# A change to a kernel

A Trainium2 kernel in Tile. Each change is traced through the code before it is run; then its result is given, and at the end why.

## The inputs

From the reference program:

~~~python
kernel_name = 'mk_gnn_preln_d4_gnn_r16_1c521f'
~~~

The reference program's inputs, by name, type and shape:

~~~text
x: float32 [3125, 256]
src: int32 [103125]
dst: int32 [103125]
edge_attr_18: float32 [103125, 18]
edge_attr_64: float32 [103125, 64]
edge_type_8: int32 [103125]
edge_weight: float32 [103125]
L0_gnn_Wqkv: float32 [256, 512]
L0_gnn_bqkv: float32 [512]
L0_gnn_Wk_rpe: float32 [18, 128]
L0_gnn_bk_rpe: float32 [128]
L0_gnn_Wq_rpe: float32 [18, 128]
L0_gnn_bq_rpe: float32 [128]
L1_gnn_Wq: float32 [256, 256]
L1_gnn_bq: float32 [256]
L1_gnn_Wk: float32 [256, 256]
L1_gnn_bk: float32 [256]
L1_gnn_Wv: float32 [256, 256]
L1_gnn_bv: float32 [256]
L1_gnn_We: float32 [64, 32]
L1_gnn_be: float32 [32]
L1_gnn_Wo: float32 [256, 256]
L1_gnn_bo: float32 [256]
L1_gnn_ln1_g: float32 [256]
L1_gnn_ln1_b: float32 [256]
L1_gnn_ln2_g: float32 [256]
L1_gnn_ln2_b: float32 [256]
L1_gnn_W1: float32 [256, 1024]
L1_gnn_b1: float32 [1024]
L1_gnn_W2: float32 [1024, 256]
L1_gnn_b2: float32 [256]
L1_gnn_alpha: float32 [1]
L1_gnn_beta: float32 [1]
L2_gnn_weight: float32 [8, 256, 256]
L2_gnn_gamma: float32 [256]
L2_gnn_beta: float32 [256]
L3_gnn_W: float32 [256, 256]
L3_gnn_attn_l: float32 [4, 64]
L3_gnn_attn_r: float32 [4, 64]
L3_gnn_bias: float32 [256]
~~~

## The kernel

This version passes the check below. Parts that the changes do not touch are left out, as marked.

~~~python
import numpy as np
import concourse.bacc as bacc
import concourse.bass as bass
import concourse.tile as tile
from concourse import mybir
from concourse.bass_utils import run_bass_kernel_spmd
F32 = mybir.dt.float32
F32R = mybir.dt.float32r
BF16 = mybir.dt.bfloat16
I32 = mybir.dt.int32
I16 = mybir.dt.int16
AF = mybir.ActivationFunctionType
OP = mybir.AluOpType
AX = mybir.AxisListType
PSUM = bass.MemoryType.PSUM
DRAM = bass.MemoryType.DRAM
N, E, D = 3125, 103125, 256
NB, B = 125, 25
CT = 34
CAP = 128 * CT
EP = E + CAP
HT = 806
BIG = 1.0e30
EW = 128 * 840
RW = 400
def run(steps):
    while True:
        try:
            next(steps)
        except StopIteration as e:
            return e.value
class Active:
    def __init__(self):
        self.steps = []
    def add(self, steps, first=False):
        self.steps.insert(0 if first else len(self.steps), steps)
    def advance(self):
        for a in list(self.steps):
            if next(a, 0) is not None:
                self.steps.remove(a)
class Gnn:
    def __init__(self, tc, I, O):
        self.tc, self.nc, self.I, self.O = tc, tc.nc, I, O
# ... lines 44 to 47 left out
    def rstd(self, pool, mv, P=NB, tag=""):
# ... lines 49 to 54 left out
        yield from self.pause(3)
# ... lines 56 to 58 left out
    def pause(self, n):
        for _ in range(n):
            yield
# ... lines 62 to 72 left out
    def transpose(self, pool, ps, x, name, gb=None, tag="tp"):
# ... lines 74 to 77 left out
        yield from self.pause(2)
# ... lines 79 to 101 left out
    def bcast_row(self, t, src):
        P, n = t.shape
        self.nc.sync.dma_start(t, bass.AP(tensor=src.tensor, offset=src.offset, ap=[[0, P], [1, n]]))
# ... lines 105 to 111 left out
    def run(self, upto=4):
        tc, nc = self.tc, self.nc
        with self.pool("const", 1) as self.c, self.pool("dram", 1, DRAM) as self.d:
            self.constants()
            self.memory()
            with (self.pool("pa", 1) as a, self.pool("pw", 2) as w, self.pool("tl", 3) as l,
                  self.pool("pps", 1, PSUM) as ps, self.pool("pp", 2, PSUM) as pp):
                self.prologue(a, w, ps)
                self.l0_tables(a, l, pp)
            flag = nc.values_load(self.flag[0:1, 0:1], min_val=0, max_val=1)
            with tc.If(flag > 0) as cmp:
                self.general()
            with cmp.Else():
                self.l0_edges()
                self.l0_attend()
                if upto > 1:
                    self.l1()
                if upto > 2:
                    self.l2()
                if upto > 3:
                    self.l3()
                else:
                    self.nc.sync.dma_start(self.O["out"], (self.X1, self.X2, self.X3)[upto - 1])
    def constants(self):
# ... lines 136 to 156 left out
        self.rp_dst = c.tile([1, B + 1], I32, name="rp_dst")
# ... lines 158 to 161 left out
    def memory(self):
        d = self.d
        self.T0kv = d.tile([N, 2, 384], F32, name="T0kv")
        self.T0q = d.tile([N, 3, 128], BF16, name="T0q")
        self.R = d.tile([EP, RW], F32, name="R")
        self.EAS = d.tile([2, 19, EW], F32, name="EAS")
# ... lines 168 to 193 left out
    def offset(self, row, b, eng=None):
        eng = eng or self.nc.sync
        if len(self.behind) > 1 and eng is self.nc.sync:
            with self.tc.issue_after(self.behind[-2].ins):
                return eng.value_load(row[0:1, b:b + 1], min_val=0, max_val=E)
        return eng.value_load(row[0:1, b:b + 1], min_val=0, max_val=E)
# ... lines 200 to 203 left out
    def prologue(self, a, w, ps):
        tc, nc, I = self.tc, self.nc, self.I
# ... lines 206 to 228 left out
        nc.vector.tensor_copy(self.rp_dst, pr)
# ... lines 230 to 232 left out
        for b in range(B):
            eng = nc.sync if b % 2 else nc.scalar
            win = bass.ds(self.offset(self.rp_dst, b, eng), CAP)
# ... lines 236 to 239 left out
        eas = [self.EAS[k].rearrange(flat).rearrange("(p c) -> p c", p=128) for k in range(2)]
        n = 19 * EW // 128 // 8
        for j in range(8):
# ... lines 243 to 246 left out
            for k in range(2):
                nc.gpsimd.dma_start(eas[k][:, j * n:(j + 1) * n], y[:, k].bitcast(F32))
# ... lines 249 to 291 left out
        for k, rp, bd in ((1, self.rp_dst, self.BD), (2, self.rp_src, self.BS)):
            cn = a.tile([1, B], F32, name="cn%d" % k)
            nc.vector.tensor_sub(cn, rp[:, 1:], rp[:, :B])
            nc.vector.tensor_scalar(cn, cn, CAP + 0.5, 0.0, op0=OP.is_gt, op1=OP.add,
# ... lines 296 to 321 left out
        for t in range(CT):
            nc.scalar.dma_start(self.R[E + t * 128:E + (t + 1) * 128], z)
# ... lines 324 to 348 left out
            q = a.tile([CT, B, 128], BF16, name=nm)
            for b0 in range(0, B, 4):
                n = min(4, B - b0)
                p = ps.tile([CT, 4, 128], F32, name="pr")
                for i in range(n):
                    nc.tensor.transpose(p[:, i], t[:, b0 + i], self.ident)
                nc.scalar.copy(q[:, b0:b0 + n], p[:, :n])
            nc.sync.dma_start(r.rearrange("b t p -> t b p"), q)
    def l0_tables(self, a, l, pp):
        nc, I = self.nc, self.I
        w0 = a.tile([128, 2, 512], F32, name="w0")
        self.load_w(w0, I["L0_gnn_Wqkv"])
        b0 = a.tile([1, 512], F32, name="b0")
        nc.sync.dma_start(b0, I["L0_gnn_bqkv"].rearrange("(o n) -> o n", o=1))
        for b in range(B):
            sl = slice(b * NB, (b + 1) * NB)
            x = l.tile([NB, D], F32, name="x")
            nc.sync.dma_start(x, I["x"][sl])
            h = l.tile([NB, D], F32, name="h")
            run(self.norm(l, x, h, AF.Relu))
            hT = run(self.transpose(l, pp, h, "hT"))
            p = pp.tile([NB, 512], F32, name="p")
            nc.tensor.matmul(p, lhsT=self.ones[0:1, :NB], rhs=b0, start=True, stop=False)
            for k in range(2):
                nc.tensor.matmul(p, lhsT=hT[:, k], rhs=w0[:, k], start=False, stop=k == 1)
            kv2 = l.tile([NB, 2, 384], F32R, name="kv2")
            self.split(kv2, p[:, 128:])
            q3 = l.tile([NB, 3, 128], BF16, name="q3")
            self.split3(l, q3, p[:, :128], 8.0 ** -0.5)
            nc.sync.dma_start(self.T0kv[sl], kv2.bitcast(F32))
            nc.scalar.dma_start(self.T0q[sl], q3)
    def rows_of(self, pool, rows, b, t0, t1, name, bufs=None):
        r = pool.tile([NB, (t1 - t0) * 128], BF16, name=name, bufs=bufs)
        self.nc.sync.dma_start(r, bass.AP(tensor=rows.tensor, offset=rows.offset + (b * CT + t0) * 128,
                                          ap=[[0, NB], [1, (t1 - t0) * 128]]))
        return r
    def onehot_edges(self, eng, o, ids, t0, t1):
        n = t1 - t0
        eng.tensor_tensor(
            o, ids[:, t0:t1, None].to_broadcast([128, n, NB]),
            self.iota_f[:, None, :NB].to_broadcast([128, n, NB]), op=OP.is_equal)
        return o
    def onehot_act(self, pool, neg, t0, t1, name):
        nc = self.nc
        o = pool.tile([128, t1 - t0, NB], F32, name=name)
        for t in range(t0, t1):
            nc.scalar.activation(o[:, t - t0], self.iota_f[:, :NB], AF.Abs, bias=neg[:, t:t + 1])
        nc.scalar.activation(o, o, AF.Relu, bias=self.ones[:, 0:1], scale=-1.0)
        return o
    def l0_edges(self):
        tc, nc, I = self.tc, self.nc, self.I
        G = CT // 2
        with (self.pool("e0", 1) as c, self.pool("ew", 2) as w, self.pool("er", 3) as w3,
              self.pool("erow", 9) as rw, self.pool("eps", 2, PSUM) as ps, self.pool("eps1", 1, PSUM) as ps1,
              tc.manual_schedule()):
            rpe = c.tile([19, 256], F32, name="rpe")
            nc.sync.dma_start(rpe, I["rpe"])
            rp2 = c.tile([128, 2, 256], F32R, name="rp2")
            zr = c.tile([128, 512], F32, name="zr")
            nc.vector.memset(zr, 0.0)
            nc.vector.tensor_copy(rp2.rearrange("p k n -> p (k n)"), zr)
            nc.vector.tensor_copy(rp2[0:19, 0], rpe)
            nc.vector.tensor_copy(rp2[32:51, 0], rpe)
            nc.vector.tensor_sub(rp2[0:19, 1], rpe, rp2[0:19, 0].bitcast(F32))
            nc.vector.tensor_sub(rp2[32:51, 1], rpe, rp2[0:19, 0].bitcast(F32))
            eas = [c.tile([128, CAP], F32R, name="eas%d" % i) for i in range(2)]
            for e in eas:
                nc.vector.tensor_copy(e.rearrange("p (a n) -> p a n", n=256),
                                      zr[:, None, :256].to_broadcast([128, 17, 256]))
            e64 = [c.tile([65, CAP], F32, name="e64%d" % i) for i in range(2)]
            We = c.tile([65, 32], F32, name="We")
            nc.sync.dma_start(We, I["We"])
            keep = c.tile([128, B, CT + 1], F32, name="keep")
            nc.vector.memset(keep, 1.0)
            nc.vector.memset(keep[:, :, 0], 0.0)
            mask = c.tile([128, 128], BF16, name="mask")
            nc.vector.tensor_scalar(mask, self.iota_f, self.iota_p, -2.0, op0=OP.is_le, op1=OP.mult)
            nit = c.tile([128, NB, CT], BF16, name="nit")
            nc.gpsimd.iota(nit, pattern=[[1, NB], [0, CT]], base=0, channel_multiplier=0,
                           allow_small_or_imprecise_dtypes=True)
# ... lines 429 to 451 stand in the diff
                    h = slice(i * CAP // 2, (i + 1) * CAP // 2)
                    nc.vector.tensor_scalar(ohl[:, h], ohl[:, h], self.iota_p[:NB], None, op0=OP.is_equal)
                    yield
                oh = w.tile([128, B, CT], BF16, name="oh")
                nc.vector.tensor_tensor(oh, hi[:, b, None].to_broadcast([128, B, CT]), nit[:, :B], op=OP.is_equal)
                yield
                m2 = m2s[b] = c.tile([128, 2, CT, B], F32, name="m2")
                active.add(earlier(b, oh))
                ol = c.tile([128, NB, CT], BF16, name="ol")
                for i in range(5):
                    h = slice(i * B, (i + 1) * B)
                    nc.vector.tensor_tensor(ol[:, h], lo[:, b, None].to_broadcast([128, B, CT]), nit[:, h],
                                            op=OP.is_equal)
                    yield
                Xn = c.tile([NB, B, CT + 1], F32, name="Xn")
                for g in range(2):
                    p = ps1.tile([128, 17, B], F32, name="sm", bufs=2)
                    for u in range(17):
                        t = g * 17 + u
                        nc.tensor.matmul(p[:NB, u], lhsT=ol[:, :, t], rhs=oh[:, :, t], start=True, stop=True)
                        if u % 6 == 5:
                            yield
                    yield from self.pause(2)
                    nc.scalar.copy(Xn[:, :, 1 + g * 17:18 + g * 17].rearrange("p h t -> p t h"), p[:NB])
                nc.vector.tensor_copy(Xn[:, :, 0], Xs[b - 1][:, :, CT] if b else self.S0)
                yield
                X = Xs[b] = w.tile([NB, B, CT + 1], F32, name="X")
                f = "p h t -> p (h t)"
                nc.vector.tensor_tensor_scan(X.rearrange(f), keep[:NB].rearrange(f), Xn.rearrange(f), 0.0,
                                             op0=OP.mult, op1=OP.add)
                yield from self.pause(2)
                Xp = w.tile([NB, 2, B, CT + 1], BF16, name="Xs")
                nc.scalar.copy(Xp[:, 0], X)
                yield from self.pause(2)
                nc.vector.tensor_sub(Xp[:, 1], X, Xp[:, 0])
                yield from self.pause(2)
                for g in range(2):
                    p = ps1.tile([128, 17, B], F32, name="sm", bufs=2)
                    for u in range(17):
                        t = g * 17 + u
                        o = ohl[:, t * 128:(t + 1) * 128]
                        for k in range(2):
                            nc.tensor.matmul(p[:, u], lhsT=o, rhs=Xp[:, k, :, t], start=k == 0, stop=k == 1)
                        if u % 3 == 2:
                            yield
                    yield from self.pause(1)
# ... lines 498 to 504 stand in the diff
                rk = w.tile([128, 2, CT], F32, name="rk")
                for k in range(2):
                    nc.vector.reduce_sum(rk[:, k], m2[:, k], axis=AX.X)
                    yield
                nc.vector.tensor_add(rk[:, 0], rk[:, 0], rk[:, 1])
                yield
                poss[b] = w.tile([128, CT], I32, name="pos")
                nc.vector.tensor_add(poss[b], rk[:, 0], bad[:, b])
            def earlier(b, oh):
                ohl, m2 = ohls[b], m2s[b]
                last = None
                for t0 in range(0, CT, 4):
                    n = min(4, CT - t0)
                    p = ps1.tile([128, 4, 128], F32, name="eq")
                    for i in range(n):
                        o = ohl[:, (t0 + i) * 128:(t0 + i + 1) * 128]
                        nc.tensor.matmul(p[:, i], lhsT=o, rhs=o, start=True, stop=False)
                        nc.tensor.matmul(p[:, i], lhsT=self.identb, rhs=mask, start=False, stop=True)
                    yield
                    yield
                    if last:
                        nc.vector.tensor_mul(*last)
                    m = w3.tile([128, 4, 128], BF16, name="m")
                    nc.scalar.activation(m[:, :n], p[:, :n], AF.Relu)
                    yield
                    yield
                    q = ps1.tile([128, 17, B], F32, name="sm", bufs=2)
                    for i in range(n):
                        nc.tensor.matmul(q[:, i], lhsT=m[:, i], rhs=oh[:, :, t0 + i], start=True, stop=True)
                    last = (m2[:, 0, t0:t0 + n], q[:, :n], oh[:, :, t0:t0 + n].rearrange("p h t -> p t h"))
                yield
                yield
# ... lines 537 to 543 stand in the diff
                    p = ps1.tile([128, 4, 32], F32, name="ep")
                    for i in range(n):
                        nc.tensor.matmul(p[:, i], lhsT=e64[b % 2][:, t0 + i::CT], rhs=We, start=True, stop=True)
                    yield from self.pause(3)
                    nc.scalar.copy(ep[:, t0:t0 + n], p[:, :n])
                    yield from self.pause(2)
                nc.sync.dma_start(self.EPD[b], ep)
            def onehot(k, part):
                b, g = divmod(k, G)
                if g % 4 == 0:
                    n = min(8, CT - 2 * g) * 128
                    if part == 0:
                        hot[k] = self.rows_of(w3, self.DLR, b, 2 * g, 2 * g + n // 128, "ohr", 4)
                    else:
                        oht = w3.tile([NB, n], F32R, name="oht")
                        nc.vector.tensor_scalar(oht, hot[k], self.iota_p[:NB], None, op0=OP.is_equal)
                        hot[k] = oht
            def project(k, u, part):
                b, g = divmod(k, G)
                if u == 0 and part == 0:
                    ps_[k] = ps.tile([128, 2, 512], F32, name="p")
                p, t = ps_[k], 2 * g + u
                if part == 0:
                    for h in range(2):
                        nc.tensor.matmul(p[:, u, 0:256], lhsT=eas[b % 2][:, t::CT], rhs=rp2[:, h], start=h == 0,
                                         stop=False, skip_group_check=True)
                else:
                    i = t % 8 * 128
                    for h in range(2):
                        nc.tensor.matmul(p[:, u, 128:512], lhsT=hot[k - g % 4][:, i:i + 128], rhs=kvs[b][:, h],
                                         start=False, stop=h == 1, skip_group_check=True)
            def row(k, part):
                if part == 0:
                    rows[k] = [rw.tile([128, 2, RW], F32, name="row")]
                    nc.scalar.copy(rows[k][0][:, :, 0:384], ps_[k][:, :, 128:512])
                elif part == 1:
                    rows[k].append(w.tile([128, 2, 128], F32, name="qk"))
                    nc.vector.tensor_mul(rows[k][1], ps_.pop(k)[:, :, 0:128], rows[k][0][:, :, 0:128])
                else:
                    nc.vector.reduce_sum(rows[k][0][:, :, 384:400],
                                         rows[k][1].rearrange("p t (h d) -> p t h d", h=16), axis=AX.X)
            def scatter(k, u):
                b, g = divmod(k, G)
                t = 2 * g + u
                i = nc.gpsimd.indirect_dma_start(
                    out=self.R, out_offset=bass.IndirectOffsetOnAxis(ap=poss[b][:, t:t + 1], axis=0),
                    in_=rows[k][0][:, u], in_offset=None, bounds_check=E - 1, oob_is_err=False)
# ... lines 591 to 605 stand in the diff
                    if i == 0:
                        if 0 <= k + 9 < K:
                            onehot(k + 9, 0)
                    if i == 1 and 0 <= k + 4 < K:
                        onehot(k + 4, 1)
                    if 0 <= k + 2 < K:
                        for j in range(i * 4 // 3, (i + 1) * 4 // 3):
                            project(k + 2, j // 2, j % 2)
                    if 0 <= k + 1 - (i == 0) < K:
                        row(k + 1 - (i == 0), (i + 2) % 3)
                    if 0 <= k and i < 2:
                        scatter(k, i)
                    active.advance()
                k += 1
    def seg_masks(self, w, ps, ids, H):
        nc = self.nc
        d = w.tile([128, CT + 1], F32, name="d")
        nc.vector.memset(d[:, 0:CT + 1:CT], -BIG)
        dt = w.tile([128, CT - 1], F32, name="dt")
        nc.vector.tensor_tensor(dt, ids[:, 1:], ids[:, :-1], op=OP.not_equal)
        yield
        nc.vector.tensor_scalar_mul(d[:, 1:CT], dt, -BIG)
        yield
        nf = w.tile([128, H, CT], F32, name="nf")
        nc.scalar.copy(nf, d[:, None, 0:CT].to_broadcast([128, H, CT]))
        nb = w.tile([128, H, CT], F32, name="nb")
        nc.scalar.copy(nb, d[:, None, 1:CT + 1].to_broadcast([128, H, CT]))
        p = ps.tile([H, 2, 128], F32, name="sp")
        nc.tensor.transpose(p[:, 0], ids[:, 0:1].to_broadcast([128, H]), self.ident)
        nc.tensor.transpose(p[:, 1], ids[:, CT - 1:CT].to_broadcast([128, H]), self.ident)
        yield from self.pause(3)
        si = w.tile([H, 128, 2], F32, name="si")
        nc.scalar.copy(si, p.rearrange("h k p -> h p k"))
        si = si.rearrange("h p k -> h (p k)")
        yield from self.pause(3)
        e = w.tile([H, 257], F32, name="e")
        nc.vector.memset(e[:, 0:257:256], -BIG)
        et = w.tile([H, 255], F32, name="et")
        nc.vector.tensor_tensor(et, si[:, 1:], si[:, :-1], op=OP.not_equal)
        yield
        nc.vector.tensor_scalar_mul(e[:, 1:256], et, -BIG)
        return nf, nb, e
    def seg_shift(self, w, ps, sc, masks, H):
        nc = self.nc
        nf, nb, e = masks
        def scan(name, neg, x, back, shape):
            o = w.tile(shape, F32, name=name)
            f = "p a b -> p (a b)"
            of, nf_, xf = ((t.rearrange(f) if len(t.shape) == 3 else t) for t in (o, neg, x))
            if back:
                of, nf_, xf = of[:, ::-1], nf_[:, ::-1], xf[:, ::-1]
            nc.vector.tensor_tensor_scan(of, nf_, xf, -BIG, op0=OP.add, op1=OP.max)
            return o
        s3 = [128, H, CT]
        F = scan("F", nf, sc, False, s3)
        yield
        G = scan("G", nb, F, True, s3)
        yield
        p = ps.tile([H, 2, 128], F32, name="sp")
        nc.tensor.transpose(p[:, 0], G[:, :, 0], self.ident)
        nc.tensor.transpose(p[:, 1], G[:, :, CT - 1], self.ident)
        yield from self.pause(3)
        q = w.tile([H, 128, 2], F32, name="q2")
        nc.scalar.copy(q, p.rearrange("h k p -> h p k"))
        yield from self.pause(3)
        F2 = scan("F2", e[:, 0:256], q, False, [H, 256])
        yield
        G2 = scan("G2", e[:, 1:257], F2, True, [H, 256])
        yield
        g2 = G2.rearrange("h (p k) -> h k p", k=2)
        r = ps.tile([128, 2, H], F32, name="sp")
        for k in range(2):
            nc.tensor.transpose(r[:, k], g2[:, k], self.ident[:H, :H])
        yield from self.pause(3)
        nc.scalar.copy(G[:, :, 0:CT:CT - 1], r.rearrange("p k h -> p h k"))
        yield
        F = scan("F", nf, G, False, s3)
        yield
        G = scan("G", nb, F, True, s3)
        yield
        nc.vector.tensor_sub(sc, sc, G)
    def l0_attend(self):
        tc, nc, I = self.tc, self.nc, self.I
# ... lines 689 to 691 left out
        with (self.pool("a1", 1) as a1, self.pool("aw", 2) as w, self.pool("ao", 4) as ohp,
# ... lines 693 to 699 left out
            blocks, ks, vs, hot, qs, ms, masks, active = {}, {}, {}, {}, {}, {}, {}, Active()
            def load(k):
                b, g = divmod(k, G)
                if g == 0:
                    v = nc.sync.value_load(self.rp_src[0:1, b:b + 1], min_val=0, max_val=E)
                    q = w.tile([NB, 3, 128], BF16, name="q", bufs=3)
                    nc.sync.dma_start(q, self.T0q[b * NB:(b + 1) * NB])
                    blocks[b] = [self.R[bass.ds(v, CAP)].rearrange("(p t) c -> p t c", p=128), q]
                win = blocks[b][0][:, GS[g][0]:GS[g][1]]
                n = GS[g][1] - GS[g][0]
                ks[k] = kp.tile([128, n, 128], F32, name="k")
                nc.sync.dma_start(ks[k], win[:, :, 0:128])
                vs[k] = vp.tile([128, n, 272], F32, name="v")
                nc.sync.dma_start(vs[k], win[:, :, 128:RW])
            def onehot(k, part):
                b, g = divmod(k, G)
                t0, t1 = GS[g]
                if part == 0:
                    far = w.tile([NB, t1 - t0, 128], F32, name="far")
                    nc.scalar.activation(far, ic[:, t0:t1], AF.Abs, bias=nmid[:, b:b + 1])
                    hot[k] = far
                else:
                    oht = w.tile([NB, t1 - t0, 128], BF16, name="oht", bufs=3)
                    nc.vector.tensor_scalar(oht, hot[k], self.half[:, b:b + 1], None, op0=OP.is_le)
                    hot[k] = oht
            def expand(k, u):
# ... lines 726 to 731 left out
                if u < t1 - t0:
                    q, pi = blocks[b][1:3]
                    nc.tensor.matmul(pi[:, t0 + u:t0 + u + 1], lhsT=hot[k][:, u], rhs=self.next[:NB],
                                     start=True, stop=True)
                    for h in range(3):
                        nc.tensor.matmul(qs[k][:, u], lhsT=hot[k][:, u], rhs=q[:, h], start=h == 0, stop=h == 2)
            def score(k, part):
# ... lines 739 to 744 left out
                elif part == 1:
# ... lines 746 to 753 left out
            def before(b):
                yield
                pi = blocks[b][2]
                ids = w.tile([128, CT], F32, name="ids", bufs=3)
                nc.vector.tensor_scalar_add(ids, pi, -1.0)
# ... lines 759 to 761 left out
                m = yield from self.seg_masks(sg, ps, ids, 16)
                masks[b] = m, ids, neg
            def rest(b):
                sc = blocks.pop(b)[-1]
                m, ids, neg = masks.pop(b)
# ... lines 767 to 771 left out
                def early(g, u):
# ... lines 773 to 777 left out
                    if g in OTHER:
                        if u == 2:
                            self.onehot_edges(nc.vector, ohs[g], ids, t0, t1)
# ... lines 781 to 789 left out
                def add(g, u):
                    t = GS[g][0] + u
                    if t == 0:
                        agg.append(ps.tile([NB, 272], F32, name="agg"))
                    if t < GS[g][1]:
                        nc.tensor.matmul(agg[0], lhsT=ohs[g][:, u], rhs=vs[b * G + g][:, u], start=t == 0,
                                         stop=t == CT - 1)
# ... lines 797 to 807 left out
                active.add(self.l0_finish(f, ps, agg[0], slice(b * NB, (b + 1) * NB), x))
            k = -6
            while k < K or active.steps:
                if k == 0:
                    self.l1_weights(a1)
                if 0 <= k + 5 < K:
                    load(k + 5)
                for i in range(5):
# ... lines 816 to 825 left out
                    if i == 4:
                        if (k + 2) % G == G - 1 and 0 <= k + 2 < K:
                            active.add(before((k + 2) // G))
                        if 0 < k <= K:
                            score(k - 1, 2)
                            if k % G == 0:
                                active.add(rest(k // G - 1), True)
                    active.advance()
                for d in (hot, vs):
                    d.pop(k + 2 if d is hot else k - 19, None)
                k += 1
    def l1_weights(self, pool):
        nc, I = self.nc, self.I
# ... lines 839 to 844 left out
    def l0_finish(self, w, ps, agg, sl, x=None):
        nc, I = self.nc, self.I
# ... lines 847 to 868 left out
        yield from self.pause(2)
        gT = yield from self.transpose(w, ps, g, "gT", self.ln1)
        yield from self.pause(2)
        p = ps.tile([NB, 512], F32, name="fp")
        yield from self.project(p, gT, self.w1, 256, 768)
        yield from self.pause(3)
        kv = w.tile([NB, 2, 264], F32, name="kv")
        nc.gpsimd.memset(kv[:, 0, 256:264], 0.0)
        nc.vector.tensor_add(kv[:, :, 0:256], p.rearrange("p (k n) -> p k n", k=2),
                             self.b1[:, 256:].rearrange("p (k n) -> p k n", k=2))
        yield
        nc.sync.dma_start(self.T1kv[sl], kv.rearrange("p k n -> p (k n)")[:, 0:520])
        p = ps.tile([NB, 512], F32, name="fp")
        yield from self.project(p[:, :256], gT, self.w1, 0, 256)
        yield from self.pause(2)
# ... lines 884 to 890 left out
        yield from self.pause(2)
        nc.vector.tensor_sub(q2[:, 1], y, q2[:, 0].bitcast(F32))
        nc.sync.dma_start(self.T1q[sl], q2.bitcast(F32))
    def l1(self):
        tc, nc, I = self.tc, self.nc, self.I
# ... lines 896 to 899 left out
        with (self.pool("b1", 1) as a1, self.pool("bw", 2) as w, self.pool("bo", 5) as ohp,
# ... lines 901 to 905 left out
            blocks, hot, qs = {}, {}, {}
            def slot(k):
                return 2 * k % M, L - 2 - 2 * k // M % (L - 1)
            def load(b):
                ew = w.tile([128, CT], F32, name="ew", bufs=3)
                nc.sync.dma_start(ew, self.ewD[:, b])
                ids = w.tile([128, CT], F32, name="ids", bufs=3)
                nc.sync.dma_start(ids, self.dlD[:, b])
                q = w.tile([NB, 2, D], F32R, name="q")
                nc.sync.dma_start(q.bitcast(F32), self.T1q[b * NB:(b + 1) * NB])
                ep = w.tile([128, CT, 32], F32, name="ep")
                nc.sync.dma_start(ep, self.EPD[b])
                neg = w.tile([128, CT], F32, name="neg")
                sc = w.tile([128, 8, CT], F32, name="sc")
                blocks[b] = ew, ids, q, ep, neg, sc
            def gather(k, u):
                m0, l0 = slot(k)
                b, g = divmod(k, G)
                nc.gpsimd.indirect_dma_start(
                    out=flat[:, m0 + u, l0 * 264:l0 * 264 + 520], out_offset=None, in_=self.T1kv,
                    in_offset=bass.IndirectOffsetOnAxis(ap=src[:, b, 2 * g + u:2 * g + u + 1], axis=0))
            def onehot(k):
                hot[k // 2] = self.rows_of(w, self.DLR, 0, 2 * k, min(2 * k + 4, B * CT), "ohr")
            def expand(k):
                b, g = divmod(k, G)
                if k % 2 == 0:
                    r = hot.pop(k // 2)
                    oht = w.tile(list(r.shape), F32R, name="oht")
                    nc.vector.tensor_scalar(oht, r, self.iota_p[:NB], None, op0=OP.is_equal)
                    hot["now"] = oht
                p = pq.tile([128, 2, D], F32, name="p")
                q = blocks[b][2]
                for u in range(2):
                    i = (k % 2 * 2 + u) * 128
                    for h in range(2):
                        nc.tensor.matmul(p[:, u], lhsT=hot["now"][:, i:i + 128], rhs=q[:, h], start=h == 0, stop=h == 1)
                qs[k] = p
            def score(k, part):
# ... lines 944 to 951 left out
                elif part == 1:
# ... lines 953 to 955 left out
            def before(b):
                ids, neg = blocks[b][1], blocks[b][4]
                nc.vector.tensor_scalar_mul(neg, ids, -1.0)
                masks[b] = yield from self.seg_masks(sg, ps, ids, 8)
            def rest(b):
                ew, ids, _, _, neg, sc = blocks.pop(b)
# ... lines 962 to 977 left out
                def add(g):
                    v, oh = vs.pop(g), ohs.pop(g)
                    for u in range(2):
                        nc.tensor.matmul(agg, lhsT=oh[:, u], rhs=v[:, u], start=g + u == 0, stop=g == G - 1 and u == 1)
# ... lines 982 to 991 left out
                active.add(finish(agg, b))
            def finish(agg, b):
                sl = slice(b * NB, (b + 1) * NB)
                yield from self.pause(2)
                x = yield from self.l1_finish(f, ps, agg, sl, min(WAIT, 1 + 8 * (B - 1 - b)))
                active.add(self.l2_table(f, ps, sl, x))
            K = B * G
            masks, active = {}, Active()
            k = -6
            while k < K or active.steps:
                if k == 0:
                    self.l1_finish_weights(a1)
                if k == -6:
                    load(0)
                elif (k + 10) % G == 0 and 0 < (k + 10) // G < B:
                    load((k + 10) // G)
                if 0 <= k + 6 < K and k % 2 == 0:
                    onehot(k + 6)
                for u in range(2):
# ... lines 1011 to 1016 left out
                    active.advance()
                if 0 <= k - 1 < K:
                    score(k - 1, 2)
                    if k % G == 0:
                        active.add(rest(k // G - 1), True)
                    elif k % G == G - 10:
                        active.add(before(k // G))
                active.advance()
                k += 1
    def l1_finish_weights(self, pool):
        nc, I = self.nc, self.I
# ... lines 1028 to 1046 left out
    def l1_finish(self, w, ps, agg, sl, wait=1):
# ... lines 1048 to 1057 left out
        yield from self.pause(wait)
# ... lines 1059 to 1066 left out
        yield from self.pause(4)
# ... lines 1068 to 1098 left out
        yield from self.pause(3)
# ... lines 1100 to 1107 left out
    def l2_table(self, w, ps, sl, x):
# ... lines 1109 to 1111 left out
        yield from self.pause(2)
# ... lines 1113 to 1115 left out
        for j in range(4):
# ... lines 1117 to 1120 left out
            yield from self.pause(2)
# ... lines 1122 to 1124 left out
    def l2(self):
        tc, nc, I = self.tc, self.nc, self.I
        with (self.pool("c1", 1) as a1, self.pool("cg", 24) as gp, self.pool("coh", 3) as ohp,
# ... lines 1128 to 1130 left out
            for b in range(B):
                sl = slice(b * NB, (b + 1) * NB)
                agg = ps.tile([NB, D], F32, name="agg")
                for t in range(CT):
# ... lines 1135 to 1138 left out
                    nc.gpsimd.indirect_dma_start(
                        out=r, out_offset=None, in_=self.T2,
                        in_offset=bass.IndirectOffsetOnAxis(ap=ix[:, b, t:t + 1], axis=0))
# ... lines 1142 to 1146 left out
    def l2_finish(self, a1, w, ps, pq):
        nc, I = self.nc, self.I
# ... lines 1149 to 1163 left out
        for k in range(2):
            mv = w.tile([128, 2], F32, name="mv2")
            nc.vector.bn_aggr(mv, st[:, k].rearrange("p b s -> p (b s)"))
            rs, nm = run(self.rstd(w, mv, 128))
# ... lines 1168 to 1178 left out
        for b in range(B):
# ... lines 1180 to 1188 left out
            run(self.norm(w, x, h, AF.Relu))
            hT = run(self.transpose(w, ps, h, "hT"))
            p = ps.tile([NB, D], F32, name="agg")
            run(self.project(p, hT, wf, 0, D))
# ... lines 1193 to 1206 left out
    def l3(self):
        tc, nc, I = self.tc, self.nc, self.I
        with (self.pool("d1", 1) as a1, self.pool("dg", 3) as gp, self.pool("do", 4) as ohp,
# ... lines 1210 to 1213 left out
            for b in range(B):
# ... lines 1215 to 1219 left out
                ids = dl[:, b]
                f = gp.tile([128, CT, 260], F32, name="f")
                p = ps.tile([128, CT, 4], F32, name="p")
                for t in range(CT):
                    nc.gpsimd.indirect_dma_start(
                        out=f[:, t], out_offset=None, in_=self.T3,
                        in_offset=bass.IndirectOffsetOnAxis(ap=src[:, b, t:t + 1], axis=0))
# ... lines 1227 to 1233 left out
                run(self.seg_shift(w, ps, sc, run(self.seg_masks(w, ps, ids, 4)), 4))
                nc.scalar.activation(f[:, :, D:260], sc.rearrange("p h t -> p t h"), AF.Exp)
                agg = ps.tile([NB, 260], F32, name="agg")
                for t0 in range(0, CT, 2):
                    oh = ohp.tile([128, 2, NB], F32, name="oh")
                    self.onehot_edges(nc.vector, oh, ids, t0, t0 + 2)
# ... lines 1240 to 1244 left out
                run(self.l3_finish(w, ps, agg, sl))
# ... lines 1246 to 1260 left out
    def general(self):
        tc, nc, I = self.tc, self.nc, self.I
# ... lines 1263 to 1271 left out
        for H, dv, bounds, tile_, finish, weights in (
# ... lines 1273 to 1276 left out
            with (self.pool("g1", 1) as c, self.pool("gw", 1) as w, self.pool("gf", 1) as f,
# ... lines 1278 to 1282 left out
                with tc.For_i(0, B, 1) as b:
                    sl = bass.ds(b * NB, NB)
# ... lines 1285 to 1307 left out
                    if finish:
                        run(finish(f, ps, acc, sl))
# ... lines 1310 to 1327 left out
    def g_bounds(self, c, bounds, b):
        nc = self.nc
        t = c.tile([1, 2], I32, name="bd")
        nc.sync.dma_start(t, bounds[bass.ds(b, 1)])
        return tuple(nc.values_load(t[0:1, k:k + 1], min_val=0, max_val=HT) for k in range(2))
    def g_base(self, w, b):
        t = w.tile([128, 1], F32, name="base")
        self.nc.sync.dma_start(t, self.BASE[bass.ds(b, 1)].rearrange("o p -> p o"))
        return t
    def g_ints(self, w, k, j, name):
        t = w.tile([128, 1], I32, name=name)
        self.nc.sync.dma_start(t, self.I["meta"][bass.ds(j * 128, 128), k:k + 1])
        return t
    def g_ids(self, w, b, j):
        di = self.g_ints(w, 1, j, "di")
        ids = w.tile([128, 1], F32, name="ids")
        self.nc.vector.tensor_sub(ids, di, self.g_base(w, b))
        return ids
# ... lines 1346 to 1351 left out
    def g_onehot(self, w, ps, ids):
        oh = w.tile([128, NB], F32, name="oh")
        self.nc.vector.tensor_scalar(oh, self.iota_f[:, :NB], ids, None, op0=OP.is_equal)
        return oh, self.g_transpose(w, ps, oh, NB, F32, "oht")
    def g_expand(self, w, ps, oht, table, b, n, parts, dt, name):
# ... lines 1357 to 1360 left out
        nc.sync.dma_start(x.bitcast(F32) if dt == F32R else x, table[bass.ds(b * NB, NB)])
# ... lines 1362 to 1365 left out
    def g_l0_edges(self, w, ps, b, j, S):
        nc = self.nc
        ids = self.g_ids(w, b, j)
        bad = w.tile([128, 1], F32, name="bad")
        nc.vector.tensor_scalar(bad, ids, 0.0, None, op0=OP.is_lt)
        nc.vector.scalar_tensor_tensor(bad, ids, NB - 0.5, bad, op0=OP.is_gt, op1=OP.add)
# ... lines 1372 to 1402 left out
        nc.sync.dma_start(ea, self.I["ea18"][:, bass.ds(j * 128, 128)])
# ... lines 1404 to 1407 left out
        oh, oht = self.g_onehot(w, ps, ids)
        kv = self.g_expand(w, ps, oht, self.T0kv, b, 384, 2, F32R, "kv")
        qp = w.tile([128, 128], F32, name="qp")
        nc.vector.tensor_copy(qp, row[:, 0:128])
        nc.vector.tensor_add(row[:, 0:128], row[:, 128:256], kv[:, 0:128])
        nc.vector.tensor_copy(row[:, 128:384], kv[:, 128:384])
        nc.vector.tensor_mul(qp, qp, row[:, 0:128])
        nc.vector.reduce_sum(row[:, 384:400], qp.rearrange("p (h d) -> p h d", h=16), axis=AX.X)
        nc.gpsimd.indirect_dma_start(
            out=self.R, out_offset=bass.IndirectOffsetOnAxis(ap=pos[:, 0:1], axis=0),
            in_=row, in_offset=None, bounds_check=E - 1, oob_is_err=False)
    def g_l0_tile(self, w, ps, b, j):
        nc = self.nc
        r = w.tile([128, RW], F32, name="r")
        nc.sync.dma_start(r, self.R[bass.ds(j * 128, 128)])
        sp = w.tile([NB, 2], F32, name="sp")
        nc.sync.dma_start(sp, self.SPAN[bass.ds(b, 1)].rearrange("o p k -> (o p) k"))
        fi = w.tile([NB, 1], F32, name="fi")
        nc.sync.dma_start(fi, self.FIRST[bass.ds(j, 1)].to_broadcast([NB, 1]))
# ... lines 1427 to 1442 left out
    def g_gather(self, w, table, ix, n, width):
        t = w.tile([128, width], F32, name="gat")
        self.nc.gpsimd.indirect_dma_start(out=t[:, 0:n], out_offset=None, in_=table,
                                          in_offset=bass.IndirectOffsetOnAxis(ap=ix, axis=0))
        return t
    def g_l1_tile(self, w, ps, b, j):
        nc = self.nc
        ids = self.g_ids(w, b, j)
        kv = self.g_gather(w, self.T1kv, self.g_ints(w, 0, j, "si"), 520, 528)
        ea = w.tile([65, 128], F32, name="ea")
        nc.sync.dma_start(ea, self.I["ea64"][:, bass.ds(j * 128, 128)])
        ew = w.tile([128, 1], F32, name="ew")
        nc.sync.dma_start(ew, self.I["ew"][bass.ds(j * 128, 128)].rearrange("(p o) -> p o", o=1))
        ep = ps.tile([128, 32], F32, name="a")
        nc.tensor.matmul(ep, lhsT=ea, rhs=self.We, start=True, stop=True)
        oh, oht = self.g_onehot(w, ps, ids)
        q = self.g_expand(w, ps, oht, self.T1q, b, D, 2, F32R, "q")
        k3 = kv[:, 0:D].rearrange("p (h d) -> p h d", h=8)
        nc.vector.tensor_add(k3, k3, ep[:, None].to_broadcast([128, 8, 32]))
        nc.vector.tensor_mul(kv[:, 0:D], kv[:, 0:D], q)
# ... lines 1463 to 1465 left out
        return sc, kv[:, 264:528], oh, oht
# ... lines 1467 to 1469 left out
    def g_l2_tile(self, w, ps, b, j):
        nc = self.nc
        ids = self.g_ids(w, b, j)
# ... lines 1473 to 1475 left out
        return self.g_gather(w, self.T2, ix, D, D), self.g_onehot(w, ps, ids)[0]
    def g_l3_tile(self, w, ps, b, j):
        nc = self.nc
        ids = self.g_ids(w, b, j)
        f = self.g_gather(w, self.T3, self.g_ints(w, 0, j, "si"), 260, 260)
        oh, oht = self.g_onehot(w, ps, ids)
# ... lines 1482 to 1500 left out
def host(inputs):
    a = {k: np.asarray(v) for k, v in inputs.items()}
    def edges(x, fill):
        return np.concatenate([x, np.full((CAP,) + x.shape[1:], fill, x.dtype)])
    def cols(x):
        x = np.concatenate([x.T, np.ones((1, E), x.dtype)])
        return np.ascontiguousarray(np.concatenate([x, np.zeros((x.shape[0], EW - E), x.dtype)], 1))
    r = {"x": a["x"],
# ... lines 1509 to 1511 left out
         "ea18": cols(a["edge_attr_18"]), "ea64": cols(a["edge_attr_64"]),
# ... lines 1513 to 1521 left out
def kernel(**inputs):
    arrays = host(inputs)
    nc = bacc.Bacc("TRN2", target_bir_lowering=False, num_devices=1)
    I = {k: nc.dram_tensor(k, v.shape, mybir.dt.from_np(v.dtype), kind="ExternalInput").ap()
         for k, v in arrays.items()}
    O = {"out": nc.dram_tensor("out", (N, D), F32, kind="ExternalOutput").ap()}
    with tile.TileContext(nc) as tc:
        Gnn(tc, I, O).run()
    return run_bass_kernel_spmd(nc, [arrays], core_ids=[0]).results[0]["out"]
~~~

## The check

Each version is built for the chip and then run in the instruction-level simulator with its race detector on. The run must end, and the outputs must be finite and agree with the reference within bounds. A version can fail by a data race, a semaphore race, a deadlock, NaN or inf, wrong values, a read of memory that it has not written, or a refusal by the build. The simulator fills memory that was never written with NaN and refuses most reads of bytes that still belong to an earlier tile. Tile gives a tile its slot at its first write; tiles of one tag take their slots in the order in which the code first writes them, while other ready work may be reordered; a deadlock over slots is found when the kernel is built. The race detector takes semaphore waits and drains, with what follows from them, as order. Queue order serves between TensorE's matmuls and transposes, except in the row-tile case below; on another engine it does not order a compute instruction's write after an earlier compute instruction's read, whatever the distance. It also counts as data races, when nothing orders them, two engines on one PSUM bank and 32-partition quadrant, reads included; two matmuls from different row tiles of one tiling mode into one bank and quadrant; and two Pool instructions in which different Q7 cores both read or both write the same 16 partitions, the cores being counted from each operand's start partition. A wait on an engine's compute instruction covers its earlier compute instructions. Most reads of SBUF or PSUM bytes last written under another tensor's name are refused, padding included.

## Change 1, to the kernel above

~~~diff
--- before.py
+++ after.py
@@ -429,23 +429,28 @@
             lo = self.keep(c, self.loD, BF16, "lo")
             hi = self.keep(c, self.hiD, BF16, "hi")
             bad = self.keep(c, self.badD, F32, "bad")
-            kvs, ohls, poss, Xs, hot, ps_, rows, m2s, wins, active = {}, {}, {}, {}, {}, {}, {}, {}, {}, Active()
+            kvs, ohls, poss, Xs, hot, ps_, rows, m2s, active = {}, {}, {}, {}, {}, {}, {}, {}, Active()
             done = set()
-            def load(b, what):
-                if b >= B:
-                    return
-                if b not in wins:
-                    wins[b] = bass.ds(nc.sync.value_load(self.rp_dst[0:1, b:b + 1], min_val=0, max_val=E), CAP)
-                if what == "ids":
+            def load_ids(b):
+                if b < B:
                     ohls[b] = self.rows_of(c, self.LOR, b, 0, CT, "ohl")
-                elif what == "features":
-                    for k in range(2):
-                        nc.sync.dma_start(eas[b % 2][32 * k:32 * k + 19].bitcast(F32), self.EAS[k][:, wins[b]])
-                elif what == "nodes":
-                    kvs[b] = w.tile([NB, 2, 384], F32R, name="kv")
-                    nc.sync.dma_start(kvs[b].bitcast(F32), self.T0kv[b * NB:(b + 1) * NB])
-                else:
-                    nc.sync.dma_start(e64[b % 2], I["ea64"][:, wins[b]])
+            def loads(b):
+                kvs[b] = w.tile([NB, 2, 384], F32R, name="kv")
+                nc.sync.dma_start(kvs[b].bitcast(F32), self.T0kv[b * NB:(b + 1) * NB])
+                v = nc.sync.value_load(self.rp_dst[0:1, b:b + 1], min_val=0, max_val=E)
+                for k in range(2):
+                    nc.sync.dma_start(eas[b % 2][32 * k:32 * k + 19].bitcast(F32), self.EAS[k][:, bass.ds(v, CAP)])
+                    yield from self.pause(4)
+                if b == 0:
+                    yield from more(0)
+                if b + 1 < B:
+                    yield from more(b + 1)
+            def more(b):
+                v = nc.sync.value_load(self.rp_dst[0:1, b:b + 1], min_val=0, max_val=E)
+                n = CAP // 4
+                for k in range(4):
+                    nc.sync.dma_start(e64[b % 2][:, k * n:(k + 1) * n], I["ea64"][:, bass.ds(v + k * n, n)])
+                    yield from self.pause(5)
             def places(b):
                 ohl = ohls[b]
                 for i in range(2):
@@ -498,7 +503,7 @@
                     nc.vector.tensor_mul(m2[:, 1, g * 17:(g + 1) * 17], p,
                                          oh[:, :, g * 17:(g + 1) * 17].rearrange("p h t -> p t h"))
                     if g:
-                        load(b + 1, "ids")
+                        load_ids(b + 1)
                     yield
                 while b not in done:
                     yield
@@ -537,7 +542,6 @@
                 nc.vector.tensor_mul(*last)
                 done.add(b)
             def features(b):
-                load(b + 1, "more")
                 ep = w.tile([128, CT, 32], F32, name="ep")
                 for t0 in range(0, CT, 4):
                     n = min(4, CT - t0)
@@ -591,15 +595,13 @@
                 if k or u:
                     tc.declare_no_dep(i.ins, group="scatter", reason="the rows are distinct")
                 tc.add_to_no_dep_group("scatter", i.ins)
-            for what in ("ids", "more"):
-                load(0, what)
+            load_ids(0)
             K = B * G
             k = -G
             while k < K:
                 if k % G == 0 and k // G + 1 < B:
                     b = k // G + 1
-                    load(b, "nodes")
-                    load(b, "features")
+                    active.add(loads(b))
                     active.add(places(b))
                     active.add(features(b))
                 for i in range(3):
~~~

### Trace

1. The hunks, in the diff's order.
 - Setup hunk: `wins` and `load(b, what)` go. `load_ids(b)` loads `ohls[b]` (tag `ohl`). The generator `loads(b)` loads `kvs[b]` (tag `kv` of `w`) and two 19-row parts of `eas[b % 2]`, then runs `more(0)` when b is 0 and `more(b + 1)` when that block exists. `more(b)` loads `e64[b % 2]` in four column quarters, 5 steps apart.
 - `places` hunk: `load(b + 1, "ids")` becomes `load_ids(b + 1)`.
 - `features` hunk: the leading `load(b + 1, "more")` goes.
 - Main-loop hunk: the loads before the loop shrink to `load_ids(0)`, and the "nodes" and "features" loads become `active.add(loads(b))`, in front of `places` and `features`.

2. `load_ids`. The old "ids" branch made the same `rows_of(c, self.LOR, b, 0, CT, "ohl")` call behind the same `b >= B` guard, and the call for block 0 before the loop additionally loaded a register that this branch did not use. Block 0 is still loaded before the loop, and block b+1 at g = 1 of the second matmul pass in `places(b)`, after that pass's reads of `ohl`. The last call has b + 1 = 25, which the guard skips. `places(0)` finds `ohls[0]`. Nothing is lost here.

3. Window arithmetic. CAP = 128 * 34 = 4352, so n = CAP // 4 = 1088 and four quarters cover 0..4351. `I["ea64"]` has EW = 128 * 840 = 107520 columns. With v at most E = 103125, the last quarter ends at 103125 + 3264 + 1088 = 107477, below 107520. A host array of 64 rows plus a row of ones fits `e64` with 65 partitions. The slice `[32 * k:32 * k + 19]` of `eas` covers partitions 0..18 and 32..50, as before. The accesses stay in bounds, and DMA issued from SP into SBUF is legal.

4. The pace of the generators. `Active.advance` calls `next(a, 0)` once for each generator in list order, and the loop calls it three times per k. With G = CT // 2 = 17 there are 51 advances per block. Number the advances from 0 at k = -17. At that trip k % G == 0 and b = k // G + 1 = 0, so the list becomes loads(0), places(0), features(0).

5. `loads(0)` by hand.
 - Advance 0: kv tile and DMA, the register load, the `eas[0]` DMA for k = 0, then `pause(4)`.
 - Advance 4: the `eas[0]` DMA for k = 1, then `pause(4)`.
 - Advance 8: `more(0)` starts: register load, quarter 0 of `e64[0]`.
 - Advances 13, 18 and 23: quarters 1, 2 and 3.
 - Advance 28: `more(1)` starts; its quarters come at 28, 33, 38 and 43. The generator ends at 48, before features(1) is added in front of advance 51.

6. Is `eas` written before use? `project(k + 2, ...)` starts only when k + 2 = 0, that is k = -2, whose first advance is number 45. Both `eas[0]` DMAs are issued by advance 4. For block 1 the loads start at k = 0 into `eas[1]`, and project reads that buffer from k = 15. For block 2 they start at k = 17 into `eas[0]`, whose last reader in block 0 was project(16) at k = 14. The `kv` tag has two slots: block 2's tile is written at k = 17, when the last read of block 0's at k = 14 has been issued, and Tile carries the wait. This part closes.

7. Is `e64` written before use? `features(b)` now opens with `ep = w.tile(...)`, n = 4, p = ps1.tile and then:
 `nc.tensor.matmul(p[:, i], lhsT=e64[b % 2][:, t0 + i::CT], rhs=We, start=True, stop=True)`
 No yield stands before that matmul in the hunk or in the printed lines after it; the first is the `pause(3)` behind the matmuls. Its first step therefore runs in advance 0 for b = 0, directly after the first steps of loads(0) and places(0). It emits matmuls with lhsT = `e64[0][:, 0::34]`, ..., `[:, 3::34]`.

8. Who wrote `e64[0]` by then? Its creation is `e64 = [c.tile([65, CAP], F32, name="e64%d" % i) for i in range(2)]`. Unlike `eas`, which is filled from `zr`, it gets no memset in the printed setup. In the old code `for what in ("ids", "more"): load(0, what)` filled it before the loop; the new pre-loop line is only `load_ids(0)`. The sole remaining writer of `e64[0]` for block 0 is `more(0)`, whose first DMA comes at advance 8.

9. Could scheduling put the DMA ahead of the read? The body is under `tc.manual_schedule()`, and dependencies follow the traced order. The matmul at advance 0 precedes the DMA at advance 8 in that order, so the pair is a write after a read: the DMA is held behind the matmul, never the reverse. No semaphore wait can order the matmul after a DMA traced later.

10. How much of block 0 is hit? One features group takes `pause(3)` and `pause(2)`, so groups issue at advances 0, 5, 10, 15, 20, 25, 30, 35, 40. Each operand steps 34 columns over the whole width, 128 columns in all, about 32 in each quarter. Groups at 0 and 5 meet no quarter written; those at 10, 15 and 20 meet one, two and three; only from 25 on are all four in place. So the first five groups, t = 0..19, read unwritten columns.

11. Later blocks. `features(1)` starts at advance 51, after `more(1)`'s last quarter at 43. For block b >= 1, `more(b + 1)` issues at local advances 8, 13, 18 and 23, before the next block's features. It writes `e64[(b + 1) % 2]` while features(b) reads the other buffer. The defect is confined to block 0's beginning.

12. Weighing. The new register loads, quarter DMAs and double buffers close. The block 0 reads of `e64[0]` do not: on every schedule the first matmul of `features(0)` reads a tile that no earlier instruction writes. The memory read is unwritten, or holds the bytes of an earlier tile at that address, which the check refuses; NaN in `EPD[0]` would only follow from the same read. A refusal by the builder over a tile without a slot is a lesser possibility. The forecast is a failure as a read of unwritten memory.

Verdict before the run: it reads memory that it has not written, or goes out of bounds (chance of passing: 3 in 100).

### Result

The version read memory that it had not written, or went out of bounds.

~~~text
RuntimeError: Attempt to read data for sbuf tensor e640_4925 (id: 1032) accessed memory that's potentially conflicting with
  - bt_1485 (line 309, 
~~~

## Trying a fix

Step 8 found it: `e640_4925` (id 1032) is `e64[0]`, read by `features(0)` before `more(0)` writes it. The other tile, `bt_1485`, carries line 309, in a left-out part; the message is cut there. Block 0's quarters must all be issued before the loop.

~~~diff
--- before.py
+++ after.py
@@ -442,6 +442,4 @@
                     nc.sync.dma_start(eas[b % 2][32 * k:32 * k + 19].bitcast(F32), self.EAS[k][:, bass.ds(v, CAP)])
                     yield from self.pause(4)
-                if b == 0:
-                    yield from more(0)
                 if b + 1 < B:
                     yield from more(b + 1)
@@ -597,4 +595,5 @@
                 tc.add_to_no_dep_group("scatter", i.ins)
             load_ids(0)
+            run(more(0))
             K = B * G
             k = -G
~~~

`run(more(0))` issues all four quarters, 4352 columns, before advance 0, so the first matmul follows them. `more(1)` moves from advance 28 to 8, into the other buffer; `more(2)` starts at 59, after `features(0)` issued its last matmuls at 40. No tile is added, so space is unchanged. A second fault hidden behind this read, in the left-out lines or the race check, is the remaining risk, and a small one. Chance of passing: 92 in 100.

The patched version passed the check.

The run confirms that writing `e64[0]` ahead of the loop lets block 0's reads pass the check; the patched version was not run on a chip. This cures the fault. It gives up the pacing of block 0's four quarters, while every later block keeps it. The two hunks were run together, so neither is proven alone. The try's "must all be issued before the loop" is stricter than the need: all four quarters must stand ahead of the first matmul of `features(0)` in the code's order, since that matmul steps over the whole width.

## Why change 1 failed

The deciding rule is in the check's text: most reads of bytes that still belong to an earlier tile are refused, this one among them. Before the change, `load(0, "more")` ahead of the loop protected the first features step. The message does not print the reading instruction, but the matmul in `features` is the only read of `e64` in the printed `l0_edges`. A chip would be harmed: by the code's order the first groups would multiply stale bytes into `EPD[0]`.

The trace in hindsight. The forecast was right, and steps 7 and 8 decided it. The recounts hold: 28, 33, 38, 43 for `more(1)` in the failing version, 107477 as the end of the last quarter's window, and nine groups at advances 0 to 40, the first five meeting unwritten quarters. Step 8 rested on "no memset in the printed setup". The result narrows the open choice of step 12: at least some of the bytes read belonged to an earlier tile, and the build did not refuse the kernel. The patched version's pass agrees with steps 6 and 11 that the later loads and double buffers close.

To carry over. When loads move from before a loop into a generator that is stepped alongside its consumers, count the steps to each read and to the last write that it needs, beginning with the first block, where no earlier trip has filled the buffer.
